# A change to a kernel

A Trainium2 kernel in raw Bass. Each change is traced through the code before it is run; then its result is given, and at the end why.

## The kernel

This version passes the check below.

~~~python
from contextlib import ExitStack
import concourse.bass as bass
from concourse import mybir
P = 128
F32 = mybir.dt.float32
F32R = mybir.dt.float32r
I32 = mybir.dt.int32
ALU = mybir.AluOpType
ACT = mybir.ActivationFunctionType
AX_X = mybir.AxisListType.X
TILES = 4
HK = 4
CHUNK = 500
RESIDENT = 8
PASSING = 18
STATIC = PASSING + 1
BASE = STATIC + 1
SORTED = 24
RING = 8
HOME_AT = 8
LAPS_AT = 12
PE_SLOTS = 4
OUT_SLOTS = 4
BIAS_SLOTS = 8
def retrieval_scores(nc, user_t_in, indices, table, w_fuse, b_fuse, last_item, w_proj, b_proj, out):
    H, B = user_t_in.shape
    K = indices.shape[1] // TILES
    V = table.shape[0]
    CHUNKS = V // CHUNK
    LAST = V - 1
    COLUMNS = SORTED + K
    assert B == TILES * P and H == HK * P and V % CHUNK == 0 and (CHUNKS - 1) % RESIDENT == 0
    assert BASE < SORTED < K and RING % 2 == 0 and PASSING % 2 == 0 and PE_SLOTS % 2 == 0
    user_dram = user_t_in.rearrange("(k p) n -> k p n", p=P)
    wf_dram = w_fuse.rearrange("(s k p) n -> s p k n", s=2, p=P)
    wp_dram = w_proj.rearrange("(k p) v -> p k v", p=P)
    bp_dram = b_proj.rearrange("(a v) -> a v", a=1)
    out_dram = out.rearrange("(t p) v -> t p v", p=P)
    with ExitStack() as ctx:
        def sb(name, shape, dt=F32):
            return ctx.enter_context(nc.sbuf_tensor(name, shape, dt))
        def sem(name):
            return ctx.enter_context(nc.semaphore(name))
        w_hi = sb("w_hi", [P, RESIDENT, HK, CHUNK], F32R)
        w_lo = sb("w_lo", [P, RESIDENT, HK, CHUNK], F32R)
        w_raw = sb("w_raw", [P, 2, HK, CHUNK])
        f_hi = sb("f_hi", [P, TILES, HK, P], F32R)
        f_lo = sb("f_lo", [P, TILES, HK, P], F32R)
        ring = sb("ring", [P, RING, H])
        home = sb("home", [P, H])
        total = sb("total", [P, 2, H])
        early = sb("early", [P, 2, HK, 512])
        user_t = early[:, 0, :, 0:B]
        wf_user = early[:, 1, :, 0:H]
        bias = early[:, :, :, :].rearrange("p a k n -> p (a k) n")
        wf_ret = sb("wf_ret", [P, HK, H])
        ret_t = sb("ret_t", [P, HK, P])
        out_sb = sb("out_sb", [P, OUT_SLOTS, CHUNK])
        idx = out_sb[:, 0, 0:TILES * K].bitcast(I32)
        flags = out_sb[:, 1, 0:TILES * K]
        bias_rows = out_sb[0:RESIDENT, 2, 0:CHUNK]
        ones_row = out_sb[0:1, 3, 0:P]
        ident = sb("ident", [P, P])
        key = sb("key", [P, TILES * K])
        key_left = sb("key_left", [P, 2, K])
        key_sorted = sb("key_sorted", [P, SORTED])
        rows = sb("rows", [P, TILES, COLUMNS], I32)
        lap_row = sb("lap_row", [P, 1], I32)
        n_inner = sb("n_inner", [P, TILES])
        most = sb("most", [1, TILES])
        over = sb("over", [1, 2, TILES])
        left = sb("left", [1, TILES])
        laps_i = sb("laps_i", [1, TILES], I32)
        n_left = sb("n_left", [P, TILES])
        last_col = sb("last_col", [P, HK])
        last_mean = sb("last_mean", [P, TILES, HK])
        bf_col = sb("bf_col", [P, HK])
        banks = [ctx.enter_context(nc.psum_tensor(f"bank{i}", [P, 512], F32)) for i in range(8)]
        fused_ps = banks[0:HK]
        tr_ps = banks[4]
        wide_ps = banks[5:8]
        phase2_ps = banks[0:TILES]
        first_idx_landed = sem("first_idx_landed")
        idx_landed = sem("idx_landed")
        user_landed = [sem(f"user_landed{k}") for k in range(HK)]
        wf_user_landed = [sem(f"wf_user_landed{k}") for k in range(HK)]
        wf_ret_landed = sem("wf_ret_landed")
        last_landed = sem("last_landed")
        bf_landed = sem("bf_landed")
        bias_rows_landed = sem("bias_rows_landed")
        w_landed = [[sem(f"w_landed{e}_{h}") for h in range(2)] for e in range(2)]
        bias_landed = [sem(f"bias_landed{s}") for s in range(BIAS_SLOTS)]
        out_stored = [sem(f"out_stored{s}") for s in range(OUT_SLOTS)]
        slot_landed = [sem(f"slot_landed{p}") for p in range(RING)]
        home_landed = [sem(f"home_landed{t}") for t in range(TILES)]
        lap_row_set = [sem(f"lap_row_set{t}") for t in range(TILES)]
        lap_landed = sem("lap_landed")
        zeroed = sem("zeroed")
        ident_ready = sem("ident_ready")
        ones_ready = sem("ones_ready")
        dve_step = sem("dve_step")
        rows_ready = sem("rows_ready")
        rest_ready = sem("rest_ready")
        counted = sem("counted")
        counts_moved = sem("counts_moved")
        laps_ready = sem("laps_ready")
        left_ready = sem("left_ready")
        left_spread = sem("left_spread")
        n_left_ready = sem("n_left_ready")
        last_mean_ready = sem("last_mean_ready")
        added = sem("added")
        slot_summed = sem("slot_summed")
        summed = sem("summed")
        user_fused = sem("user_fused")
        bias_spread = sem("bias_spread")
        bias_ready = sem("bias_ready")
        ret_turned = sem("ret_turned")
        ret_ready = sem("ret_ready")
        fused = sem("fused")
        f_hi_ready = sem("f_hi_ready")
        f_ready = sem("f_ready")
        hi_ready = sem("hi_ready")
        lo_ready = sem("lo_ready")
        projected = sem("projected")
        evacuated = sem("evacuated")
        def place(t, i):
            return (PASSING * t + i) % RING
        def slot_uses(t, i):
            return (PASSING * t + i) // RING + 1
        def pairs(t):
            return (PASSING - (PE_SLOTS if t == 0 else 0)) // 2
        def adds_done(t, j):
            return sum(pairs(u) for u in range(t)) + j
        def group_of(t, c):
            return TILES * c + t if c >= RESIDENT else RESIDENT * t + c
        block = ctx.enter_context(nc.Block())
        @block.sync
        def _(sp):
            def load_chunk(c):
                for h in range(2):
                    if c >= 2:
                        sp.wait_ge(lo_ready, 2 * (c - 2) + h + 1)
                    sp.dma_start(w_raw[:, c % 2, 2 * h:2 * h + 2, :],
                                 wp_dram[:, 2 * h:2 * h + 2, c * CHUNK:(c + 1) * CHUNK])\
                      .then_inc(w_landed[c % 2][h], 16)
            def load_bias(c):
                sp.dma_start(bias[:, c % BIAS_SLOTS:c % BIAS_SLOTS + 1, 0:CHUNK],
                             bp_dram[:, c * CHUNK:(c + 1) * CHUNK].unsqueeze(1).to_broadcast([P, 1, CHUNK]))\
                  .then_inc(bias_landed[c % BIAS_SLOTS], 16)
            def store(t, c):
                g = group_of(t, c)
                sp.wait_ge(evacuated, g + 1)
                sp.dma_start(out_dram[t, :, c * CHUNK:(c + 1) * CHUNK], out_sb[:, g % OUT_SLOTS, :])\
                  .then_inc(out_stored[g % OUT_SLOTS], 16)
            sp.dma_start(idx[:, 0:K], indices[:, 0:K]).then_inc(first_idx_landed, 16)
            for k in range(HK):
                sp.dma_start(wf_user[:, k, :], wf_dram[0, :, k, :]).then_inc(wf_user_landed[k], 16)
                if k == 0:
                    sp.dma_start(idx[:, K:TILES * K], indices[:, K:TILES * K]).then_inc(idx_landed, 16)
            sp.dma_start(last_col[:], last_item).then_inc(last_landed, 16)
            sp.dma_start(bias_rows, b_proj[0:RESIDENT * CHUNK].rearrange("(c n) -> c n", n=CHUNK))\
              .then_inc(bias_rows_landed, 16)
            load_chunk(0)
            sp.dma_start(bf_col[:], b_fuse).then_inc(bf_landed, 16)
            load_chunk(1)
            sp.dma_start(wf_ret[:], wf_dram[1]).then_inc(wf_ret_landed, 16)
            for c in range(2, 6):
                load_chunk(c)
            for c in range(RESIDENT):
                if c < 2:
                    load_chunk(c + 6)
                store(0, c)
            for c in range(RESIDENT):
                store(1, c)
                if c < 2:
                    load_chunk(RESIDENT + c)
            for c in range(RESIDENT):
                store(2, c)
            for c in range(RESIDENT):
                store(3, c)
                load_bias(RESIDENT + c)
                if c in (3, 5):
                    load_chunk(RESIDENT + 2 + c // 4)
            for c in range(RESIDENT, CHUNKS):
                for t in range(TILES):
                    store(t, c)
                if c + BIAS_SLOTS < CHUNKS:
                    load_bias(c + BIAS_SLOTS)
                if c + 4 < CHUNKS:
                    load_chunk(c + 4)
            for s in range(OUT_SLOTS):
                sp.wait_ge(out_stored[s], 16 * CHUNKS)
        @block.gpsimd
        def _(pool):
            nc.gpsimd.memset(ident[:], 0.0).then_inc(zeroed, 1)
            nc.gpsimd.memset(ones_row, 1.0).then_inc(ones_ready, 1)
            pool.wait_ge(zeroed, 1)
            nc.gpsimd.affine_select(out=ident[:], in_=ident[:], compare_op=ALU.not_equal, fill=1.0, base=0,
                                    pattern=[[-1, P]], channel_multiplier=1).then_inc(ident_ready, 1)
            def gather(to, column, **how):
                return nc.gpsimd.indirect_dma_start(
                    out=to, out_offset=None, in_=table,
                    in_offset=bass.IndirectOffsetOnAxis(ap=column, axis=0), **how)
            def place_free(t, i):
                q = PASSING * t + i - RING
                if q < 0:
                    return
                u, j = q // PASSING, q % PASSING
                if j >= 2 * pairs(u):
                    pool.wait_ge(slot_summed, j - 2 * pairs(u) + 1)
                else:
                    pool.wait_ge(added, adds_done(u, max(1, j // 2)))
            def gather_home(t):
                if t:
                    pool.wait_ge(added, adds_done(t - 1, pairs(t - 1)))
                gather(home[:], rows[:, t, PASSING:STATIC]).then_inc(home_landed[t], 16)
            def more_laps(t):
                if t == 0:
                    pool.wait_ge(laps_ready, 1)
                pool.wait_ge(rest_ready, t + 1)
                laps = pool.value_load(laps_i[0:1, t:t + 1], min_val=2, max_val=COLUMNS - PASSING)
                with pool.Fori(1, laps) as lap:
                    pool.wait_ge(home_landed[t], lap * 16)
                    pool.sem_inc(lap_landed, 1)
                    nc.gpsimd.tensor_copy(lap_row[:], rows[:, t, bass.ds(lap + PASSING, 1)]).then_inc(lap_row_set[t], 1)
                    pool.wait_ge(lap_row_set[t], lap)
                    pool.sem_inc(lap_landed, 1)
                    gather(home[:], lap_row[:], compute_op=ALU.add).then_inc(home_landed[t], 16)
            for t in range(TILES):
                for i in range(PASSING):
                    if t == 0 and i % 8 == 0:
                        pool.wait_ge(rows_ready, i // 8 + 1)
                    elif i == 0:
                        pool.wait_ge(rows_ready, SORTED // 8 + t)
                    if i == HOME_AT:
                        if t == 0:
                            pool.wait_ge(rows_ready, SORTED // 8)
                        gather_home(t)
                    if i == LAPS_AT:
                        more_laps(t)
                    place_free(t, i)
                    gather(ring[:, place(t, i), :], rows[:, t, i:i + 1]).then_inc(slot_landed[place(t, i)], 16)
        @block.scalar
        def _(act):
            for k in range(HK):
                act.dma_start(user_t[:, k, :], user_dram[k]).then_inc(user_landed[k], 16)
            def split_hi(c):
                slot = c % RESIDENT
                for h in range(2):
                    act.wait_ge(w_landed[c % 2][h], 16 * (c // 2) + 16)
                    if c >= RESIDENT and h == 0:
                        act.wait_ge(projected, group_of(TILES - 1, c - RESIDENT) + 1)
                    nc.scalar.copy(w_hi[:, slot, 2 * h:2 * h + 2, :], w_raw[:, c % 2, 2 * h:2 * h + 2, :])\
                      .then_inc(hi_ready, 1)
            def spread_bias(c):
                act.wait_ge(bias_spread, c + 1)
                nc.scalar.copy(bias[:, c, 0:CHUNK], wide_ps[c % 3][:, 0:CHUNK]).then_inc(bias_ready, 1)
            def mean(t):
                if t:
                    act.wait_ge(ret_turned, t)
                    act.wait_ge(fused, HK * t)
                else:
                    act.wait_ge(slot_summed, PE_SLOTS)
                for k in range(HK):
                    nc.scalar.activation(ret_t[:, k, :], tr_ps[:, k * P:(k + 1) * P], ACT.Identity,
                                         bias=last_mean[:, t, k:k + 1], scale=1.0 / K).then_inc(ret_ready, 1)
            def fused_hi(t):
                for n in range(HK):
                    act.wait_ge(fused, HK * t + n + 1)
                    nc.scalar.activation(f_hi[:, t, n, :], fused_ps[n][:, t * P:(t + 1) * P], ACT.Identity,
                                         bias=bf_col[:, n:n + 1]).then_inc(f_hi_ready, 1)
            split_hi(0)
            split_hi(1)
            for c in range(3):
                spread_bias(c)
            split_hi(2)
            for c in range(3, 6):
                spread_bias(c)
            split_hi(3)
            for c in range(6, RESIDENT):
                spread_bias(c)
            act.wait_ge(last_mean_ready, TILES)
            mean(0)
            act.wait_ge(bf_landed, 16)
            fused_hi(0)
            for c in range(4, RESIDENT):
                split_hi(c)
            for t in range(1, TILES):
                mean(t)
                fused_hi(t)
            for c in range(RESIDENT, CHUNKS):
                split_hi(c)
        @block.vector
        def _(dve):
            steps = [0]
            def then(instruction):
                steps[0] += 1
                instruction.then_inc(dve_step, 1)
                dve.wait_ge(dve_step, steps[0])
            def keys(a, b):
                here, raw = key[:, a:b], idx[:, a:b]
                then(nc.vector.tensor_scalar(here, raw, 0.0, float(V), ALU.is_lt, ALU.mult))
                then(nc.vector.scalar_tensor_tensor(here, raw, float(LAST), here, ALU.min, ALU.add))
                then(nc.vector.tensor_scalar(here, here, 0.0, -1.0, ALU.max, ALU.mult))
            def sort(t):
                src = key[:, t * K:(t + 1) * K]
                for n in range(SORTED // 8):
                    top = key_sorted[:, 8 * n:8 * n + 8]
                    then(nc.vector.max(top, src))
                    if t == 0:
                        nc.vector.tensor_scalar(rows[:, t, 8 * n:8 * n + 8], top, -1.0, None, ALU.mult)\
                          .then_inc(rows_ready, 1)
                    rest = key_left[:, n % 2, :]
                    then(nc.vector.match_replace(out=rest, in_to_replace=top, in_values=src, imm_value=-float(LAST)))
                    src = rest
                if t:
                    nc.vector.tensor_scalar(rows[:, t, 0:SORTED], key_sorted[:], -1.0, None, ALU.mult)\
                      .then_inc(rows_ready, 1)
                nc.vector.tensor_scalar(rows[:, t, SORTED:COLUMNS], src, -1.0, None, ALU.mult)\
                  .then_inc(rest_ready, 1)
                dve.wait_ge(rows_ready, SORTED // 8 + t)
                dve.wait_ge(rest_ready, t + 1)
            def count():
                then(nc.vector.tensor_scalar(flags, key[:], -float(LAST), None, ALU.is_gt))
                nc.vector.tensor_reduce(n_inner[:], flags.rearrange("p (t k) -> p t k", k=K), AX_X, ALU.add)\
                  .then_inc(counted, 1)
            def count_columns():
                dve.wait_ge(counts_moved, 1)
                then(nc.vector.tensor_reduce(most[:], tr_ps[0:1, :].rearrange("a (t p) -> a t p", p=P), AX_X, ALU.max))
                nc.vector.tensor_scalar(over[:, 0, :], most[:], BASE + 0.5, float(SORTED - BASE), ALU.is_gt, ALU.mult)
                then(nc.vector.tensor_scalar(over[:, 1, :], most[:], SORTED + 0.5, float(K), ALU.is_gt, ALU.mult))
                then(nc.vector.scalar_tensor_tensor(most[:], over[:, 0, :], float(BASE), over[:, 1, :],
                                                    ALU.add, ALU.add))
                nc.vector.tensor_scalar(laps_i[:], most[:], float(PASSING), None, ALU.subtract).then_inc(laps_ready, 1)
                nc.vector.tensor_scalar(left[:], most[:], -1.0, float(K), ALU.mult, ALU.add).then_inc(left_ready, 1)
            def last_means():
                dve.wait_ge(left_spread, 1)
                nc.vector.tensor_scalar(n_left[:], tr_ps[:, 0:TILES], 1.0 / K, None, ALU.mult).then_inc(n_left_ready, 1)
                dve.wait_ge(n_left_ready, 1)
                dve.wait_ge(last_landed, 16)
                for t in range(TILES):
                    nc.vector.tensor_scalar(last_mean[:, t, :], last_col[:], n_left[:, t:t + 1], None, ALU.mult)\
                      .then_inc(last_mean_ready, 1)
            def wait_pair(t, j):
                for i in (2 * j, 2 * j + 1):
                    dve.wait_ge(slot_landed[place(t, i)], 16 * slot_uses(t, i))
            def pair(t, j):
                p = place(t, 2 * j)
                return ring[:, p:p + 2, :]
            def add_pair(t, j):
                if j == 1:
                    if t == 1:
                        dve.wait_ge(slot_summed, PE_SLOTS)
                    elif t:
                        dve.wait_ge(ret_turned, t - 1)
                    wait_pair(t, 0)
                    before = pair(t, 0)
                else:
                    dve.wait_ge(added, adds_done(t, j - 1))
                    before = total[:]
                wait_pair(t, j)
                nc.vector.tensor_tensor(total[:], before, pair(t, j), ALU.add).then_inc(added, 1)
            def add_home(t):
                if t == 0:
                    dve.wait_ge(laps_ready, 1)
                laps = dve.value_load(laps_i[0:1, t:t + 1], min_val=2, max_val=COLUMNS - PASSING)
                dve.wait_ge(added, adds_done(t, pairs(t) - 1))
                dve.wait_ge(home_landed[t], laps * 16)
                nc.vector.tensor_tensor(total[:, 0, :], total[:, 0, :], home[:], ALU.add).then_inc(added, 1)
            def add_halves(t):
                dve.wait_ge(added, adds_done(t, pairs(t)))
                nc.vector.tensor_tensor(total[:, 0, :], total[:, 0, :], total[:, 1, :], ALU.add).then_inc(summed, 1)
            def split_lo(c, halves=(0, 1)):
                for h in halves:
                    dve.wait_ge(hi_ready, 2 * c + h + 1)
                    nc.vector.tensor_tensor(w_lo[:, c % RESIDENT, 2 * h:2 * h + 2, :], w_raw[:, c % 2, 2 * h:2 * h + 2, :],
                                            w_hi[:, c % RESIDENT, 2 * h:2 * h + 2, :].bitcast(F32), ALU.subtract)\
                      .then_inc(lo_ready, 1)
            def fused_lo(t):
                for n in range(HK):
                    dve.wait_ge(f_hi_ready, HK * t + n + 1)
                    nc.vector.scalar_tensor_tensor(f_lo[:, t, n, :], fused_ps[n][:, t * P:(t + 1) * P],
                                                   bf_col[:, n:n + 1], f_hi[:, t, n, :].bitcast(F32),
                                                   ALU.add, ALU.subtract).then_inc(f_ready, 1)
            def evacuate(t, c):
                g = group_of(t, c)
                dve.wait_ge(projected, g + 1)
                if g >= OUT_SLOTS:
                    dve.wait_ge(out_stored[g % OUT_SLOTS], 16 * (g // OUT_SLOTS))
                if c < RESIDENT:
                    ps = wide_ps[g % 3]
                    if t == 0:
                        dve.wait_ge(bias_ready, c + 1)
                else:
                    ps = phase2_ps[t]
                    if t == 0:
                        dve.wait_ge(bias_landed[c % BIAS_SLOTS], 16 * (c // BIAS_SLOTS))
                nc.vector.tensor_tensor(out_sb[:, g % OUT_SLOTS, :], ps[:, 0:CHUNK], bias[:, c % BIAS_SLOTS, 0:CHUNK],
                                        ALU.add).then_inc(evacuated, 1)
            dve.wait_ge(first_idx_landed, 16)
            keys(0, K)
            sort(0)
            dve.wait_ge(idx_landed, 16)
            keys(K, TILES * K)
            count()
            sort(1)
            add_pair(0, 1)
            count_columns()
            add_pair(0, 2)
            last_means()
            split_lo(0, (0,))
            add_pair(0, 3)
            split_lo(0, (1,))
            add_pair(0, 4)
            split_lo(1, (0,))
            add_pair(0, 5)
            split_lo(1, (1,))
            add_pair(0, 6)
            split_lo(2, (0,))
            add_home(0)
            split_lo(2, (1,))
            sort(2)
            split_lo(3)
            fused_lo(0)
            for c in range(RESIDENT):
                add_pair(1, c + 1)
                if c < 4:
                    split_lo(c + 4)
                evacuate(0, c)
                if c == 5:
                    sort(3)
            add_home(1)
            add_halves(1)
            fused_lo(1)
            for t in range(1, TILES - 1):
                for c in range(RESIDENT):
                    if c < 4:
                        add_pair(t + 1, 2 * c + 1)
                        add_pair(t + 1, 2 * c + 2)
                    elif c == 4:
                        add_home(t + 1)
                    elif c == 5:
                        add_halves(t + 1)
                    elif c == 7:
                        fused_lo(t + 1)
                    evacuate(t, c)
            for c in range(RESIDENT):
                evacuate(TILES - 1, c)
                if c in (2, 3, 4, 5):
                    split_lo(RESIDENT + c // 2 - 1, (c % 2,))
            for c in range(RESIDENT, CHUNKS):
                for t in range(TILES):
                    evacuate(t, c)
                    if c + 2 < CHUNKS and t in (0, 2):
                        split_lo(c + 2, (t // 2,))
        @block.tensor
        def _(pe):
            def user_part(k):
                pe.wait_ge(user_landed[k], 16)
                pe.wait_ge(wf_user_landed[k], 16)
                for n in range(HK):
                    m = nc.tensor.matmul(fused_ps[n][:, :], wf_user[:, k, n * P:(n + 1) * P], user_t[:, k, :],
                                         start=(k == 0), stop=(k == HK - 1))
                m.then_inc(user_fused, 1)
            def spread_bias(c):
                if c == 0:
                    pe.wait_ge(bias_rows_landed, 16)
                if c >= 3:
                    pe.wait_ge(bias_ready, c - 2)
                nc.tensor.matmul(wide_ps[c % 3][:, 0:CHUNK], ident[0:RESIDENT, c:c + 1].to_broadcast([RESIDENT, P]),
                                 bias_rows, start=True, stop=True).then_inc(bias_spread, 1)
            def sum_in(rows_in, first=False, last=False):
                for k in range(HK):
                    m = nc.tensor.matmul(tr_ps[:, k * P:(k + 1) * P], rows_in[:, k * P:(k + 1) * P], ident[:],
                                         start=(first and k == 0), stop=last, skip_group_check=True)
                return m
            def turn_sum(t):
                pe.wait_ge(summed, t)
                pe.wait_ge(ret_ready, HK * t)
                for k in range(HK):
                    m = nc.tensor.transpose(tr_ps[:, k * P:(k + 1) * P], total[:, 0, k * P:(k + 1) * P], ident[:])
                m.then_inc(ret_turned, 1)
            def fuse(t):
                if t == 0:
                    pe.wait_ge(wf_ret_landed, 16)
                for k in range(HK):
                    pe.wait_ge(ret_ready, HK * t + k + 1)
                    for n in range(HK):
                        m = nc.tensor.matmul(fused_ps[n][:, t * P:(t + 1) * P], wf_ret[:, k, n * P:(n + 1) * P],
                                             ret_t[:, k, :], start=False, stop=(k == HK - 1), skip_group_check=True)
                        if k == HK - 1:
                            m.then_inc(fused, 1)
            def project(t, slot, ps, first=False, halfway=None):
                for k in range(HK):
                    if first:
                        pe.wait_ge(f_ready, HK * t + k + 1)
                    if halfway is not None and k == HK // 2:
                        turn_sum(halfway)
                    hi, lo = w_hi[:, bass.ds(slot, 1), k, :], w_lo[:, bass.ds(slot, 1), k, :]
                    for f, w, begin in ((f_hi, hi, k == 0), (f_hi, lo, False), (f_lo, hi, False)):
                        m = nc.tensor.matmul(ps[:, 0:CHUNK].unsqueeze(1), f[:, t, k, :], w, start=begin,
                                             stop=(f is f_lo and k == HK - 1))
                m.then_inc(projected, 1)
            def project_resident(t, c, halfway=None):
                g = group_of(t, c)
                if t == 0:
                    pe.wait_ge(lo_ready, 2 * (c + 1))
                if g >= 3:
                    pe.wait_ge(evacuated, g - 2)
                else:
                    pe.wait_ge(bias_ready, RESIDENT)
                project(t, c, wide_ps[g % 3], first=(c == 0), halfway=halfway)
            user_part(0)
            user_part(1)
            pe.wait_ge(ident_ready, 1)
            pe.wait_ge(counted, 1)
            for t in range(TILES):
                m = nc.tensor.matmul(tr_ps[0:1, t * P:(t + 1) * P], n_inner[:, t:t + 1], ident[:],
                                     start=True, stop=True)
            m.then_inc(counts_moved, 1)
            user_part(2)
            pe.wait_ge(ones_ready, 1)
            pe.wait_ge(left_ready, 1)
            nc.tensor.matmul(tr_ps[:, 0:TILES], ones_row, left[:], start=True, stop=True).then_inc(left_spread, 1)
            user_part(3)
            for c in range(RESIDENT):
                spread_bias(c)
            pe.wait_ge(n_left_ready, 1)
            for i in range(2 * pairs(0), PASSING):
                if i == PASSING - 2:
                    pe.wait_ge(added, adds_done(0, pairs(0)))
                    sum_in(total[:, 0, :])
                    sum_in(total[:, 1, :])
                pe.wait_ge(slot_landed[place(0, i)], 16 * slot_uses(0, i))
                m = sum_in(ring[:, place(0, i), :], first=(i == 2 * pairs(0)), last=(i == PASSING - 1))
                m.then_inc(slot_summed, 1)
            fuse(0)
            for c in range(RESIDENT):
                project_resident(0, c)
            turn_sum(1)
            fuse(1)
            for t in range(1, TILES):
                for c in range(RESIDENT):
                    halfway = t + 1 if c == RESIDENT - 2 and t + 1 < TILES else None
                    project_resident(t, c, halfway)
                    if halfway is not None:
                        fuse(halfway)
            def stream(c, slot):
                pe.wait_ge(lo_ready, 2 * (c + 1))
                for t in range(TILES):
                    pe.wait_ge(evacuated, TILES * c + t - (TILES - 1))
                    project(t, slot, phase2_ps[t])
            for base in range(RESIDENT, CHUNKS - 1, RESIDENT):
                with pe.Fori(0, RESIDENT) as j:
                    stream(base + j, j)
            stream(CHUNKS - 1, 0)
def kernel(**inputs):
    import numpy as np
    import concourse.bacc as bacc
    from concourse.bass_utils import run_bass_kernel_spmd
    nc = bacc.Bacc("TRN2", target_bir_lowering=False, num_devices=1, dynamic_dma_scratch_size=8192)
    user, indices, table, w_fuse, b_fuse, w_proj, b_proj = (np.asarray(inputs[name]) for name in (
        "r_user_rep", "r_indices", "L0_rec_item_embeddings", "L0_rec_W_fuse", "L0_rec_b_fuse", "L0_rec_W_proj",
        "L0_rec_b_proj"))
    laid = {
        "user_t": user.T,
        "indices": indices.reshape(TILES, P, -1).transpose(1, 0, 2).reshape(P, -1),
        "item_embeddings": table,
        "w_fuse": w_fuse,
        "b_fuse": b_fuse.reshape(HK, P).T,
        "last_item": table[-1].reshape(HK, P).T,
        "w_proj": w_proj,
        "b_proj": b_proj,
    }
    arrays, args = {}, []
    for name, a in laid.items():
        arrays[name] = np.ascontiguousarray(a)
        args.append(nc.dram_tensor(name, a.shape, mybir.dt.from_np(a.dtype), kind="ExternalInput").ap())
    shape = (user.shape[0], w_proj.shape[1])
    args.append(nc.dram_tensor("logits", shape, F32, kind="ExternalOutput").ap())
    retrieval_scores(nc, *args)
    r = run_bass_kernel_spmd(nc, [arrays], core_ids=[0])
    return r.results[0]["logits"]
~~~

## The check

Each version is built for the chip and then run in the instruction-level simulator with its race detector on. The run must end, and the outputs must be finite and agree with the reference within bounds. A version can fail by a data race, a semaphore race, a deadlock, NaN or inf, wrong values, a read of memory that it has not written, or a refusal by the build. The simulator fills memory that was never written with NaN and refuses most reads of bytes that still belong to an earlier tile. The race detector takes semaphore waits and drains, with what follows from them, as order. Queue order serves between TensorE's matmuls and transposes, except in the row-tile case below; on another engine it does not order a compute instruction's write after an earlier compute instruction's read, whatever the distance. It also counts as data races, when nothing orders them, two engines on one PSUM bank and 32-partition quadrant, reads included; two matmuls from different row tiles of one tiling mode into one bank and quadrant; and two Pool instructions in which different Q7 cores both read or both write the same 16 partitions, the cores being counted from each operand's start partition. A wait on an engine's compute instruction covers its earlier compute instructions. Most reads of SBUF or PSUM bytes last written under another tensor's name are refused, padding included.

## Change 1, to the kernel above

~~~diff
--- before.py
+++ after.py
@@ -12,14 +12,17 @@
 HK = 4
 CHUNK = 500
 RESIDENT = 8
-PASSING = 18
+PASSING = 17
 STATIC = PASSING + 1
 BASE = STATIC + 1
 SORTED = 24
 RING = 8
 HOME_AT = 8
 LAPS_AT = 12
-PE_SLOTS = 4
+DVE_FIRST = 9
+PE_FIRST = PASSING - DVE_FIRST
+AHEAD = 5
+HOME_AFTER = 14
 OUT_SLOTS = 4
 BIAS_SLOTS = 8
 def retrieval_scores(nc, user_t_in, indices, table, w_fuse, b_fuse, last_item, w_proj, b_proj, out):
@@ -30,7 +33,7 @@
     LAST = V - 1
     COLUMNS = SORTED + K
     assert B == TILES * P and H == HK * P and V % CHUNK == 0 and (CHUNKS - 1) % RESIDENT == 0
-    assert BASE < SORTED < K and RING % 2 == 0 and PASSING % 2 == 0 and PE_SLOTS % 2 == 0
+    assert BASE < SORTED < K and AHEAD + 2 * (RESIDENT - 2) == PASSING
     user_dram = user_t_in.rearrange("(k p) n -> k p n", p=P)
     wf_dram = w_fuse.rearrange("(s k p) n -> s p k n", s=2, p=P)
     wp_dram = w_proj.rearrange("(k p) v -> p k v", p=P)
@@ -48,7 +51,7 @@
         f_lo = sb("f_lo", [P, TILES, HK, P], F32R)
         ring = sb("ring", [P, RING, H])
         home = sb("home", [P, H])
-        total = sb("total", [P, 2, H])
+        total = sb("total", [P, H])
         early = sb("early", [P, 2, HK, 512])
         user_t = early[:, 0, :, 0:B]
         wf_user = early[:, 1, :, 0:H]
@@ -57,23 +60,26 @@
         ret_t = sb("ret_t", [P, HK, P])
         out_sb = sb("out_sb", [P, OUT_SLOTS, CHUNK])
         idx = out_sb[:, 0, 0:TILES * K].bitcast(I32)
+        key = out_sb[:, 0, TILES * K:2 * TILES * K]
         flags = out_sb[:, 1, 0:TILES * K]
         bias_rows = out_sb[0:RESIDENT, 2, 0:CHUNK]
-        ones_row = out_sb[0:1, 3, 0:P]
+        ones_row = out_sb[0:1, 1, TILES * K:TILES * K + P]
+        kept = ([ret_t[:, k, :] for k in range(HK)] + [out_sb[:, 3, j * P:(j + 1) * P] for j in range(3)]
+                + [out_sb[:, 1, CHUNK - P:CHUNK]])
+        last_rows = sb("last_rows", [P, H])
         ident = sb("ident", [P, P])
-        key = sb("key", [P, TILES * K])
         key_left = sb("key_left", [P, 2, K])
         key_sorted = sb("key_sorted", [P, SORTED])
+        mask = sb("mask", [P, TILES, SORTED])
         rows = sb("rows", [P, TILES, COLUMNS], I32)
         lap_row = sb("lap_row", [P, 1], I32)
         n_inner = sb("n_inner", [P, TILES])
         most = sb("most", [1, TILES])
         over = sb("over", [1, 2, TILES])
         left = sb("left", [1, TILES])
+        taken = sb("taken", [P, 2, TILES])
         laps_i = sb("laps_i", [1, TILES], I32)
         n_left = sb("n_left", [P, TILES])
-        last_col = sb("last_col", [P, HK])
-        last_mean = sb("last_mean", [P, TILES, HK])
         bf_col = sb("bf_col", [P, HK])
         banks = [ctx.enter_context(nc.psum_tensor(f"bank{i}", [P, 512], F32)) for i in range(8)]
         fused_ps = banks[0:HK]
@@ -107,10 +113,12 @@
         left_ready = sem("left_ready")
         left_spread = sem("left_spread")
         n_left_ready = sem("n_left_ready")
-        last_mean_ready = sem("last_mean_ready")
+        mask_ready = sem("mask_ready")
+        kept_ready = sem("kept_ready")
         added = sem("added")
+        home_added = sem("home_added")
+        last_added = sem("last_added")
         slot_summed = sem("slot_summed")
-        summed = sem("summed")
         user_fused = sem("user_fused")
         bias_spread = sem("bias_spread")
         bias_ready = sem("bias_ready")
@@ -127,10 +135,8 @@
             return (PASSING * t + i) % RING
         def slot_uses(t, i):
             return (PASSING * t + i) // RING + 1
-        def pairs(t):
-            return (PASSING - (PE_SLOTS if t == 0 else 0)) // 2
-        def adds_done(t, j):
-            return sum(pairs(u) for u in range(t)) + j
+        def adds_done(t, i):
+            return (DVE_FIRST + PASSING * (t - 1) if t else 0) + i + 1
         def group_of(t, c):
             return TILES * c + t if c >= RESIDENT else RESIDENT * t + c
         block = ctx.enter_context(nc.Block())
@@ -157,7 +163,7 @@
                 sp.dma_start(wf_user[:, k, :], wf_dram[0, :, k, :]).then_inc(wf_user_landed[k], 16)
                 if k == 0:
                     sp.dma_start(idx[:, K:TILES * K], indices[:, K:TILES * K]).then_inc(idx_landed, 16)
-            sp.dma_start(last_col[:], last_item).then_inc(last_landed, 16)
+            sp.dma_start(last_rows[:], last_item.to_broadcast([P, H])).then_inc(last_landed, 16)
             sp.dma_start(bias_rows, b_proj[0:RESIDENT * CHUNK].rearrange("(c n) -> c n", n=CHUNK))\
               .then_inc(bias_rows_landed, 16)
             load_chunk(0)
@@ -206,14 +212,16 @@
                 if q < 0:
                     return
                 u, j = q // PASSING, q % PASSING
-                if j >= 2 * pairs(u):
-                    pool.wait_ge(slot_summed, j - 2 * pairs(u) + 1)
+                if u == 0 and j == PASSING - 1:
+                    pool.wait_ge(ret_turned, 1)
+                elif u == 0 and j >= DVE_FIRST:
+                    pool.wait_ge(slot_summed, j - DVE_FIRST + 1)
                 else:
-                    pool.wait_ge(added, adds_done(u, max(1, j // 2)))
+                    pool.wait_ge(added, adds_done(u, j))
             def gather_home(t):
                 if t:
-                    pool.wait_ge(added, adds_done(t - 1, pairs(t - 1)))
-                gather(home[:], rows[:, t, PASSING:STATIC]).then_inc(home_landed[t], 16)
+                    pool.wait_ge(home_added, t)
+                gather(home[:], rows[:, t, 0:1]).then_inc(home_landed[t], 16)
             def more_laps(t):
                 if t == 0:
                     pool.wait_ge(laps_ready, 1)
@@ -228,18 +236,18 @@
                     gather(home[:], lap_row[:], compute_op=ALU.add).then_inc(home_landed[t], 16)
             for t in range(TILES):
                 for i in range(PASSING):
-                    if t == 0 and i % 8 == 0:
-                        pool.wait_ge(rows_ready, i // 8 + 1)
+                    if t == 0 and (i == 0 or (i + 1) % 8 == 0):
+                        pool.wait_ge(rows_ready, (i + 1) // 8 + 1)
                     elif i == 0:
                         pool.wait_ge(rows_ready, SORTED // 8 + t)
                     if i == HOME_AT:
-                        if t == 0:
-                            pool.wait_ge(rows_ready, SORTED // 8)
                         gather_home(t)
                     if i == LAPS_AT:
                         more_laps(t)
                     place_free(t, i)
-                    gather(ring[:, place(t, i), :], rows[:, t, i:i + 1]).then_inc(slot_landed[place(t, i)], 16)
+                    skip = {} if t == 0 and i < RING else {"bounds_check": LAST - 1, "oob_is_err": False}
+                    gather(ring[:, place(t, i), :], rows[:, t, i + 1:i + 2], **skip)\
+                        .then_inc(slot_landed[place(t, i)], 16)
         @block.scalar
         def _(act):
             for k in range(HK):
@@ -255,20 +263,24 @@
             def spread_bias(c):
                 act.wait_ge(bias_spread, c + 1)
                 nc.scalar.copy(bias[:, c, 0:CHUNK], wide_ps[c % 3][:, 0:CHUNK]).then_inc(bias_ready, 1)
+            def keep(i):
+                nc.scalar.activation(kept[i], ident[:], ACT.Copy, scale=mask[:, 0, DVE_FIRST + i + 1:DVE_FIRST + i + 2])\
+                  .then_inc(kept_ready, 1)
             def mean(t):
+                act.wait_ge(ret_turned, t + 1)
                 if t:
-                    act.wait_ge(ret_turned, t)
                     act.wait_ge(fused, HK * t)
-                else:
-                    act.wait_ge(slot_summed, PE_SLOTS)
                 for k in range(HK):
-                    nc.scalar.activation(ret_t[:, k, :], tr_ps[:, k * P:(k + 1) * P], ACT.Identity,
-                                         bias=last_mean[:, t, k:k + 1], scale=1.0 / K).then_inc(ret_ready, 1)
+                    nc.scalar.mul(ret_t[:, k, :], tr_ps[:, k * P:(k + 1) * P], 1.0 / K).then_inc(ret_ready, 1)
             def fused_hi(t):
                 for n in range(HK):
                     act.wait_ge(fused, HK * t + n + 1)
                     nc.scalar.activation(f_hi[:, t, n, :], fused_ps[n][:, t * P:(t + 1) * P], ACT.Identity,
                                          bias=bf_col[:, n:n + 1]).then_inc(f_hi_ready, 1)
+            act.wait_ge(ident_ready, 1)
+            act.wait_ge(mask_ready, 1)
+            for i in range(PE_FIRST):
+                keep(i)
             split_hi(0)
             split_hi(1)
             for c in range(3):
@@ -279,7 +291,6 @@
             split_hi(3)
             for c in range(6, RESIDENT):
                 spread_bias(c)
-            act.wait_ge(last_mean_ready, TILES)
             mean(0)
             act.wait_ge(bf_landed, 16)
             fused_hi(0)
@@ -316,8 +327,11 @@
                 if t:
                     nc.vector.tensor_scalar(rows[:, t, 0:SORTED], key_sorted[:], -1.0, None, ALU.mult)\
                       .then_inc(rows_ready, 1)
+                nc.vector.tensor_scalar(mask[:, t, :], key_sorted[:], -float(LAST), None, ALU.is_gt)\
+                  .then_inc(mask_ready, 1)
                 nc.vector.tensor_scalar(rows[:, t, SORTED:COLUMNS], src, -1.0, None, ALU.mult)\
                   .then_inc(rest_ready, 1)
+                dve.wait_ge(mask_ready, t + 1)
                 dve.wait_ge(rows_ready, SORTED // 8 + t)
                 dve.wait_ge(rest_ready, t + 1)
             def count():
@@ -333,43 +347,45 @@
                                                     ALU.add, ALU.add))
                 nc.vector.tensor_scalar(laps_i[:], most[:], float(PASSING), None, ALU.subtract).then_inc(laps_ready, 1)
                 nc.vector.tensor_scalar(left[:], most[:], -1.0, float(K), ALU.mult, ALU.add).then_inc(left_ready, 1)
-            def last_means():
+            def count_left():
+                then(nc.vector.tensor_scalar(taken[:, 0, :], n_inner[:], 1.0, None, ALU.max))
+                then(nc.vector.scalar_tensor_tensor(taken[:, 1, :], n_inner[:], float(STATIC), taken[:, 0, :],
+                                                    ALU.max, ALU.subtract))
                 dve.wait_ge(left_spread, 1)
-                nc.vector.tensor_scalar(n_left[:], tr_ps[:, 0:TILES], 1.0 / K, None, ALU.mult).then_inc(n_left_ready, 1)
+                nc.vector.tensor_tensor(n_left[:], tr_ps[:, 0:TILES], taken[:, 1, :], ALU.add).then_inc(n_left_ready, 1)
                 dve.wait_ge(n_left_ready, 1)
                 dve.wait_ge(last_landed, 16)
-                for t in range(TILES):
-                    nc.vector.tensor_scalar(last_mean[:, t, :], last_col[:], n_left[:, t:t + 1], None, ALU.mult)\
-                      .then_inc(last_mean_ready, 1)
-            def wait_pair(t, j):
-                for i in (2 * j, 2 * j + 1):
-                    dve.wait_ge(slot_landed[place(t, i)], 16 * slot_uses(t, i))
-            def pair(t, j):
-                p = place(t, 2 * j)
-                return ring[:, p:p + 2, :]
-            def add_pair(t, j):
-                if j == 1:
-                    if t == 1:
-                        dve.wait_ge(slot_summed, PE_SLOTS)
-                    elif t:
-                        dve.wait_ge(ret_turned, t - 1)
-                    wait_pair(t, 0)
-                    before = pair(t, 0)
+            def add(t, i):
+                here = ring[:, place(t, i), :]
+                dve.wait_ge(slot_landed[place(t, i)], 16 * slot_uses(t, i))
+                if t == 0 and i == 0:
+                    nc.vector.tensor_scalar(total[:], here, mask[:, 0, 1:2], None, ALU.mult).then_inc(added, 1)
+                    return
+                if i == 0:
+                    dve.wait_ge(last_added, t + 1)
+                elif t and i == HOME_AFTER + 1:
+                    dve.wait_ge(home_added, t + 1)
                 else:
-                    dve.wait_ge(added, adds_done(t, j - 1))
-                    before = total[:]
-                wait_pair(t, j)
-                nc.vector.tensor_tensor(total[:], before, pair(t, j), ALU.add).then_inc(added, 1)
+                    dve.wait_ge(added, adds_done(t, i - 1))
+                nc.vector.scalar_tensor_tensor(total[:], here, mask[:, t, i + 1:i + 2], total[:],
+                                               ALU.mult, ALU.add).then_inc(added, 1)
+            def add_last(t):
+                share = n_left[:, t:t + 1]
+                if t == 0:
+                    dve.wait_ge(added, adds_done(0, DVE_FIRST - 1))
+                    nc.vector.scalar_tensor_tensor(total[:], last_rows[:], share, total[:], ALU.mult, ALU.add)\
+                      .then_inc(last_added, 1)
+                    return
+                dve.wait_ge(ret_turned, t)
+                nc.vector.tensor_scalar(total[:], last_rows[:], share, None, ALU.mult).then_inc(last_added, 1)
             def add_home(t):
+                laps = dve.value_load(laps_i[0:1, t:t + 1], min_val=2, max_val=COLUMNS - PASSING)
                 if t == 0:
-                    dve.wait_ge(laps_ready, 1)
-                laps = dve.value_load(laps_i[0:1, t:t + 1], min_val=2, max_val=COLUMNS - PASSING)
-                dve.wait_ge(added, adds_done(t, pairs(t) - 1))
+                    dve.wait_ge(last_added, 1)
+                else:
+                    dve.wait_ge(added, adds_done(t, HOME_AFTER))
                 dve.wait_ge(home_landed[t], laps * 16)
-                nc.vector.tensor_tensor(total[:, 0, :], total[:, 0, :], home[:], ALU.add).then_inc(added, 1)
-            def add_halves(t):
-                dve.wait_ge(added, adds_done(t, pairs(t)))
-                nc.vector.tensor_tensor(total[:, 0, :], total[:, 0, :], total[:, 1, :], ALU.add).then_inc(summed, 1)
+                nc.vector.tensor_tensor(total[:], total[:], home[:], ALU.add).then_inc(home_added, 1)
             def split_lo(c, halves=(0, 1)):
                 for h in halves:
                     dve.wait_ge(hi_ready, 2 * c + h + 1)
@@ -397,6 +413,9 @@
                         dve.wait_ge(bias_landed[c % BIAS_SLOTS], 16 * (c // BIAS_SLOTS))
                 nc.vector.tensor_tensor(out_sb[:, g % OUT_SLOTS, :], ps[:, 0:CHUNK], bias[:, c % BIAS_SLOTS, 0:CHUNK],
                                         ALU.add).then_inc(evacuated, 1)
+            def add_pair(t, i):
+                add(t, i)
+                add(t, i + 1)
             dve.wait_ge(first_idx_landed, 16)
             keys(0, K)
             sort(0)
@@ -404,50 +423,48 @@
             keys(K, TILES * K)
             count()
             sort(1)
-            add_pair(0, 1)
+            for i in range(5):
+                add(0, i)
             count_columns()
-            add_pair(0, 2)
-            last_means()
+            add(0, 5)
+            add(0, 6)
             split_lo(0, (0,))
-            add_pair(0, 3)
+            add(0, 7)
+            count_left()
+            add(0, 8)
+            add_last(0)
+            dve.wait_ge(laps_ready, 1)
             split_lo(0, (1,))
-            add_pair(0, 4)
             split_lo(1, (0,))
-            add_pair(0, 5)
+            add_home(0)
             split_lo(1, (1,))
-            add_pair(0, 6)
-            split_lo(2, (0,))
-            add_home(0)
-            split_lo(2, (1,))
             sort(2)
-            split_lo(3)
-            fused_lo(0)
-            for c in range(RESIDENT):
-                add_pair(1, c + 1)
-                if c < 4:
-                    split_lo(c + 4)
-                evacuate(0, c)
-                if c == 5:
-                    sort(3)
-            add_home(1)
-            add_halves(1)
-            fused_lo(1)
-            for t in range(1, TILES - 1):
+            split_lo(2)
+            sort(3)
+            add_last(1)
+            add_pair(1, 0)
+            split_lo(3, (0,))
+            add_pair(1, 2)
+            split_lo(3, (1,))
+            add(1, 4)
+            for t in range(TILES):
+                fused_lo(t)
                 for c in range(RESIDENT):
-                    if c < 4:
-                        add_pair(t + 1, 2 * c + 1)
-                        add_pair(t + 1, 2 * c + 2)
-                    elif c == 4:
-                        add_home(t + 1)
-                    elif c == 5:
-                        add_halves(t + 1)
-                    elif c == 7:
-                        fused_lo(t + 1)
+                    if t + 1 < TILES and c < RESIDENT - 2:
+                        add_pair(t + 1, AHEAD + 2 * c)
+                        if AHEAD + 2 * c + 1 == HOME_AFTER:
+                            add_home(t + 1)
+                    if t == 0 and c < 4:
+                        split_lo(c + 4)
+                    if t + 2 < TILES and c >= RESIDENT - 2:
+                        if c == RESIDENT - 2:
+                            add_last(t + 2)
+                        add_pair(t + 2, 2 * (c - RESIDENT + 2))
+                    if t == TILES - 1 and 2 <= c < 6:
+                        split_lo(RESIDENT + c // 2 - 1, (c % 2,))
                     evacuate(t, c)
-            for c in range(RESIDENT):
-                evacuate(TILES - 1, c)
-                if c in (2, 3, 4, 5):
-                    split_lo(RESIDENT + c // 2 - 1, (c % 2,))
+                if t + 2 < TILES:
+                    add(t + 2, 4)
             for c in range(RESIDENT, CHUNKS):
                 for t in range(TILES):
                     evacuate(t, c)
@@ -469,16 +486,16 @@
                     pe.wait_ge(bias_ready, c - 2)
                 nc.tensor.matmul(wide_ps[c % 3][:, 0:CHUNK], ident[0:RESIDENT, c:c + 1].to_broadcast([RESIDENT, P]),
                                  bias_rows, start=True, stop=True).then_inc(bias_spread, 1)
-            def sum_in(rows_in, first=False, last=False):
+            def sum_in(rows_in, taken, first=False, last=False):
                 for k in range(HK):
-                    m = nc.tensor.matmul(tr_ps[:, k * P:(k + 1) * P], rows_in[:, k * P:(k + 1) * P], ident[:],
+                    m = nc.tensor.matmul(tr_ps[:, k * P:(k + 1) * P], rows_in[:, k * P:(k + 1) * P], taken,
                                          start=(first and k == 0), stop=last, skip_group_check=True)
                 return m
             def turn_sum(t):
-                pe.wait_ge(summed, t)
+                pe.wait_ge(added, adds_done(t, PASSING - 1))
                 pe.wait_ge(ret_ready, HK * t)
                 for k in range(HK):
-                    m = nc.tensor.transpose(tr_ps[:, k * P:(k + 1) * P], total[:, 0, k * P:(k + 1) * P], ident[:])
+                    m = nc.tensor.transpose(tr_ps[:, k * P:(k + 1) * P], total[:, k * P:(k + 1) * P], ident[:])
                 m.then_inc(ret_turned, 1)
             def fuse(t):
                 if t == 0:
@@ -526,14 +543,14 @@
             for c in range(RESIDENT):
                 spread_bias(c)
             pe.wait_ge(n_left_ready, 1)
-            for i in range(2 * pairs(0), PASSING):
-                if i == PASSING - 2:
-                    pe.wait_ge(added, adds_done(0, pairs(0)))
-                    sum_in(total[:, 0, :])
-                    sum_in(total[:, 1, :])
+            for i in range(DVE_FIRST, PASSING):
+                if i == PASSING - 1:
+                    pe.wait_ge(home_added, 1)
+                    sum_in(total[:], ident[:])
+                pe.wait_ge(kept_ready, i - DVE_FIRST + 1)
                 pe.wait_ge(slot_landed[place(0, i)], 16 * slot_uses(0, i))
-                m = sum_in(ring[:, place(0, i), :], first=(i == 2 * pairs(0)), last=(i == PASSING - 1))
-                m.then_inc(slot_summed, 1)
+                m = sum_in(ring[:, place(0, i), :], kept[i - DVE_FIRST], first=(i == DVE_FIRST), last=(i == PASSING - 1))
+                m.then_inc(slot_summed if i < PASSING - 1 else ret_turned, 1)
             fuse(0)
             for c in range(RESIDENT):
                 project_resident(0, c)
@@ -568,7 +585,7 @@
         "item_embeddings": table,
         "w_fuse": w_fuse,
         "b_fuse": b_fuse.reshape(HK, P).T,
-        "last_item": table[-1].reshape(HK, P).T,
+        "last_item": table[-1:],
         "w_proj": w_proj,
         "b_proj": b_proj,
     }
~~~

### Trace

1. Hunks in order.
- PASSING 18→17; DVE_FIRST 9, PE_FIRST 8, AHEAD 5, HOME_AFTER 14; PE_SLOTS goes.
- `total` halves to [P,H]; `key` moves into `out_sb` slot 0, `ones_row` into slot 1; `kept` aliases `ret_t` and `out_sb` slots 3 and 1; new `last_rows`, `mask`, `taken`; `last_col` and `last_mean` go.
- Semaphores `mask_ready`, `kept_ready`, `home_added`, `last_added` come; `summed`, `last_mean_ready` go. `adds_done` counts single adds.
- SP broadcasts `last_item`.
- Pool: `place_free` and `gather_home` waits; home takes column 0, ring takes i+1; later gathers skip row LAST.
- ACT: `keep`, a plain `mean`.
- DVE: mask, `count_left`, `add`, `add_last`, `add_home`, new order. `sort(3)` moves before the evacuations.
- PE: `sum_in` with `kept`, `turn_sum` on `added`. Host: `last_item` is [1,H].

2. Columns. Home takes column 0, ring 1..17, laps `lap + PASSING` from 18. BASE is 19, so laps=2 takes column 18 only, 19 columns in all. At most 24: laps=7, lap 6 reads column 23. Above that most=24+K and laps=COLUMNS-17, equal to `max_val`. Each column is taken once.

3. Is the last-row share right? With n inner rows, K-n last rows are due. Column 0 supplies one if n=0; columns 18..most-1 supply most-max(n,18). The remainder is K-most+max(n,18)-max(n,1), which is `left + taken[:,1]`. For most=24+K, `left` is -24 and the identity holds. The 1/K now comes in `mean`. Values agree.

4. Skipped gathers leave old bytes. `skip` is empty for t=0, i<8, so each of the eight slots gets real rows first. A later skipped partition holds an old finite row, multiplied by mask 0, since `is_gt -LAST` is false for LAST and `bounds_check` LAST-1 skips exactly that index. Mask column i+1 matches; PE uses mask columns 10..17. No NaN, no unwritten read.

5. Aliases. K is not printed; the allocation needs 8K≤500, and disjoint `ones_row` and `kept[7]` (372:500) need 4K+128≤372, so K≤61. With K=50 key is 200:400, ones 200:328. The kernel is written for such a size. `key` is last read in `sort(3)`, whose `then` waits, before `evacuate(0,0)`. `flags` is read by the reduce behind `counted`; PE waits on it and DVE waits on `counts_moved`. `ones_row` is read before `left_spread`, awaited by DVE. `kept[4..7]` are read by PE before any `projected`, and evacuations wait on `projected`. `kept[0..3]` in `ret_t`: `mean(0)` waits for `ret_turned` 1, the last PE read. All names stay within one tensor. `keep` waits on `ident_ready` and `mask_ready`.

6. Space: -2048 -800 -16 -64 against +2048 +384 +32 bytes; it shrinks.

7. Operands. `n_left` takes one PSUM input and one SBUF input on DVE, legal. `scalar_tensor_tensor` over ring, mask and total has its SBUF inputs all at partition 0. The Copy ACTIVATE has a [P,1] scale; the Trainium skill lets scale be a per-partition pointer. Whether the builder accepts it with Copy is not shown, though a multiply by a column is the same form. The broadcast of [1,H] resembles the bias load.

8. Pool waits, tile 0: i=0 needs `rows_ready` 1, i=7 (column 8) 2, i=15 (column 16) 3. Slot reuse i=8..16 waits for `added` 1..9. Tile 1: q=9+i; i=0..6 wait for `slot_summed` 1..7, which PE raises for i=9..15; i=7 waits for `ret_turned` 1, i=8 for `added` 10. Tile 2, i=0: q=26, u=1, j=9, `added` 19. Slots are freed only after their readers.

9. First tile, could it hang? add(0,0..4) need gathers 0..4 only. `count_columns` needs `counts_moved`, behind two user parts. Pool at i=12 waits for `laps_ready`, raised then. `split_lo(0,(0,))` needs `split_hi(0)`, behind `keep`, behind `sort(0)`. `count_left` needs `left_spread`, behind `left_ready`. add(0,8) needs gather 8 (`added`≥1). `add_home(0)` needs `last_added` 1 and laps*16; the home gather and laps-1 adds give that. No cycle.

10. PE sums: i=9 starts the bank with k=0 only; later k find cleared bits and overwrite. By the PSUM rule one start covers the whole bank on the quadrants it writes, here all four; no other group is open there, since the earlier matmuls into `tr_ps` have stop=True, and `n_left_ready` follows the DVE read. At i=16 it waits for `home_added` 1, adds `total`, then slot place 0 at use 3. Its last matmul raises `ret_turned` to 1. TensorE matmuls complete in order, so this covers all.

11. `total` reuse. `add_last(1)` waits for `ret_turned` 1; add(1,0) waits for `last_added` 2. In the t=0 loop, pairs start at 5,7,9,11,13,15; at c=4 (13,14) `add_home(1)` follows, and add(1,15) waits for `home_added` 2. adds_done(1,16)=26 is reached at c=5. Every read-modify-write waits for its predecessor.

12. Does `add_last(2)` at t=0, c=6 deadlock? It waits for `ret_turned` 2, from `turn_sum(1)`, which PE issues after project_resident(0,7). That needs `evacuated` 5; DVE has done six. `turn_sum(1)` needs `added` 26 and `ret_ready` 4, both met. lo_ready 16 is met by the splits at c=3, with ACT's split_hi(7) fed by load_chunk(7), which needs lo_ready 12. So PE gets through. For t=1 the turn sits inside project (1,6), g=14, needing `evacuated` 12; DVE has 14. It closes.

13. `fused_lo(t)` now opens tile t. PE project(2,0) waits for `f_ready` 9; project (1,7) needs only `evacuated` 13. Fused banks are rewritten by fuse(t+1) after project(t,0) has waited for `f_ready`, so DVE reads are done. Tr bank: `turn_sum(t)` waits for `ret_ready` 4t, ordering ACT's reads.

14. Last resident tile: split_lo(8,(0,)) before evacuate(3,2) needs split_hi(8), hence `projected` 25; project(3,0) needs `evacuated` 22, and DVE has 26. split_hi(9) needs `projected` 26, likewise met. load_chunk(10), (11) wait for lo_ready 18 and 20, met at c=3 and c=5. No cycle.

15. Home: `gather_home(t)` waits for `home_added` t. For t=3 that is 3, from add_home(2) at t=1, c=4, before add(3,..) is wanted. `laps_i` is loaded after `laps_ready`. Removed waits `summed` and `last_mean_ready` have replacements in `added` and the in-tile `n_left_ready`.

16. Weighed: no race, cycle, stale read or wrong count appears. The riskiest access is `add_last(2)` overwriting `total` ahead of the evacuations; `dve.wait_ge(ret_turned, t)` closes it, and PE's `evacuated` thresholds keep it live. Residual doubt: K, Copy with a column scale, and bounded gathers in the builder. A pass is forecast.

Verdict before the run: it passes the check (chance of passing: 80 in 100).

### Result

The version passed the check. It also gave the right result on a Trainium2 chip.

## Why change 1 passed

A near version failed with a data race:

~~~text
PsumBankConflict: PSUM bank conflict (core 0): Activation READ(bank4) and the earlier PE WRITE(bank4) both use PSUM bank 4, partitions 0-31, and nothing orders them: the earlier instruction is PE instruction #65 and engine Activation is only synchronized with PE instructions through #62.
Prior Instruction I-1932 :  PE Matmult out=[dt.float32@bank4_set+384:[[512, 128], [1, 128]]] in=[dt.float32@out_sb_set+872:[[2000, 128], [1, 128]], dt.float32@ring_set+384:[[4096, 128], [1, 128]]] start_tensor_calc=False stop_tensor_calc=True tile_size=(128, 128) tile_position=(0, 0)  update:S[ret_turned]++1
[cut]
~~~

From that version to this one (the hunks that bear on the fault; 3 others are left out):

~~~diff
--- before.py
+++ after.py
@@ -213,5 +214,5 @@
                 u, j = q // PASSING, q % PASSING
                 if u == 0 and j == PASSING - 1:
-                    pool.wait_ge(ret_turned, HK)
+                    pool.wait_ge(ret_turned, 1)
                 elif u == 0 and j >= DVE_FIRST:
                     pool.wait_ge(slot_summed, j - DVE_FIRST + 1)
@@ -267,8 +268,8 @@
                   .then_inc(kept_ready, 1)
             def mean(t):
+                act.wait_ge(ret_turned, t + 1)
+                if t:
+                    act.wait_ge(fused, HK * t)
                 for k in range(HK):
-                    act.wait_ge(ret_turned, HK * t + k + 1)
-                    if k == 0 and t:
-                        act.wait_ge(fused, HK * t)
                     nc.scalar.mul(ret_t[:, k, :], tr_ps[:, k * P:(k + 1) * P], 1.0 / K).then_inc(ret_ready, 1)
             def fused_hi(t):
@@ -363,4 +364,6 @@
                 if i == 0:
                     dve.wait_ge(last_added, t + 1)
+                elif t and i == HOME_AFTER + 1:
+                    dve.wait_ge(home_added, t + 1)
                 else:
                     dve.wait_ge(added, adds_done(t, i - 1))
@@ -374,12 +377,12 @@
                       .then_inc(last_added, 1)
                     return
-                dve.wait_ge(ret_turned, HK * t)
+                dve.wait_ge(ret_turned, t)
                 nc.vector.tensor_scalar(total[:], last_rows[:], share, None, ALU.mult).then_inc(last_added, 1)
-            def add_home(t, i):
+            def add_home(t):
                 laps = dve.value_load(laps_i[0:1, t:t + 1], min_val=2, max_val=COLUMNS - PASSING)
                 if t == 0:
                     dve.wait_ge(last_added, 1)
                 else:
-                    dve.wait_ge(added, adds_done(t, i))
+                    dve.wait_ge(added, adds_done(t, HOME_AFTER))
                 dve.wait_ge(home_landed[t], laps * 16)
                 nc.vector.tensor_tensor(total[:], total[:], home[:], ALU.add).then_inc(home_added, 1)
@@ -488,6 +491,4 @@
                     m = nc.tensor.matmul(tr_ps[:, k * P:(k + 1) * P], rows_in[:, k * P:(k + 1) * P], taken,
                                          start=(first and k == 0), stop=last, skip_group_check=True)
-                    if last:
-                        m.then_inc(ret_turned, 1)
                 return m
             def turn_sum(t):
@@ -495,6 +496,6 @@
                 pe.wait_ge(ret_ready, HK * t)
                 for k in range(HK):
-                    nc.tensor.transpose(tr_ps[:, k * P:(k + 1) * P], total[:, k * P:(k + 1) * P], ident[:])\
-                      .then_inc(ret_turned, 1)
+                    m = nc.tensor.transpose(tr_ps[:, k * P:(k + 1) * P], total[:, k * P:(k + 1) * P], ident[:])
+                m.then_inc(ret_turned, 1)
             def fuse(t):
                 if t == 0:
@@ -550,6 +551,5 @@
                 pe.wait_ge(slot_landed[place(0, i)], 16 * slot_uses(0, i))
                 m = sum_in(ring[:, place(0, i), :], kept[i - DVE_FIRST], first=(i == DVE_FIRST), last=(i == PASSING - 1))
-                if i < PASSING - 1:
-                    m.then_inc(slot_summed, 1)
+                m.then_inc(slot_summed if i < PASSING - 1 else ret_turned, 1)
             fuse(0)
             for c in range(RESIDENT):
~~~

The tight place is bank 4 between PE's writes and ACT's reads in `mean(t)`. The four matmuls or transposes of k = 0..3 all write `tr_ps`, one 2 KiB bank, on all quadrants. ACT may read none of it until k = 3 is done. Two lines secure that: the single increment on the last instruction (`m.then_inc(slot_summed if i < PASSING - 1 else ret_turned, 1)`, and `m.then_inc(ret_turned, 1)` in `turn_sum`), and `act.wait_ge(ret_turned, t + 1)` before the loop over k. In the other direction, `pe.wait_ge(ret_ready, HK * t)` holds the next writes.

The near version raised `ret_turned` for each k, and ACT waited for `HK * t + k + 1`. The message fits k = 0 of tile 0: ACT is synchronized through PE #62, while #65 writes `bank4_set+384`, the k = 3 columns, from `ring_set+384` with `out_sb_set+872`, which is `kept[7]` (500 + 372). The columns are disjoint, but the bank and quadrant are shared. The rule stands in the message and in the Trainium skill's PSUM page: guard by bank × quadrant, not by address.

The near version also lacked `dve.wait_ge(home_added, t + 1)` before the add that follows the home add into `total`; its message does not reach that pair.

The trace in hindsight. The forecast was right. Step 10 decided it: it puts the increment of `ret_turned` on the last matmul and says that this covers all, which is what the near version broke. It does so for tile 0 only. Step 13 gives only the reverse order, ACT's reads before PE's next writes, and no step quotes `act.wait_ge(ret_turned, t + 1)` for tiles 1 to 3. Step 11 closes the near version's other gap with `home_added` 2 before add(1,15). Steps 5 and 6 rest on a guessed K of 50. The pass settles that the aliases fit, and that the Copy with a column scale and the bounded gathers are accepted and give right values, on the chip too.

To carry over. When a change moves or splits the increment that releases a PSUM reader, check that it follows the last write into that bank and quadrant. Disjoint columns of one bank do not permit a finer handoff to another engine.
